# A change to a kernel

A Trainium2 kernel in raw Bass. Each change is traced through the code before it is run; then its result is given, and at the end why.

## The inputs

From the reference program:

~~~python
kernel_name = 'mk_perceiver_d2_seqx_r4_6d7c9e'
~~~

The reference program's inputs, by name, type and shape:

~~~text
x: float32 [1, 128, 256]
ctx_1024: float32 [1, 12544, 256]
mask_BxSxS2_ff1: float32 [1, 128, 12544]
L0_xattn_Wq: float32 [256, 256]
L0_xattn_bq: float32 [256]
L0_xattn_Wk: float32 [256, 256]
L0_xattn_bk: float32 [256]
L0_xattn_Wv: float32 [256, 256]
L0_xattn_bv: float32 [256]
L0_attn_ln1_w: float32 [256]
L0_attn_ln1_b: float32 [256]
L0_attn_q_w: float32 [64, 256]
L0_attn_q_b: float32 [64]
L0_attn_k_w: float32 [64, 256]
L0_attn_k_b: float32 [64]
L0_attn_v_w: float32 [256, 256]
L0_attn_v_b: float32 [256]
L0_attn_o_w: float32 [256, 256]
L0_attn_o_b: float32 [256]
L0_attn_ln2_w: float32 [256]
L0_attn_ln2_b: float32 [256]
L0_attn_f1_w: float32 [1024, 256]
L0_attn_f1_b: float32 [1024]
L0_attn_f2_w: float32 [256, 1024]
L0_attn_f2_b: float32 [256]
L0_ffn_w_gate: float32 [1024, 256]
L0_ffn_w_up: float32 [1024, 256]
L0_ffn_w_down: float32 [256, 1024]
L1_xattn_Wq: float32 [256, 256]
L1_xattn_bq: float32 [256]
L1_xattn_Wk: float32 [256, 256]
L1_xattn_bk: float32 [256]
L1_xattn_Wv: float32 [256, 256]
L1_xattn_bv: float32 [256]
L1_xattn_Wo: float32 [256, 256]
L1_xattn_bo: float32 [256]
L1_attn_time_decay: float32 [256]
L1_attn_time_first: float32 [256]
L1_attn_time_mix: float32 [256]
L1_attn_combined_mix: float32 [256]
L1_attn_Wk: float32 [256, 256]
L1_attn_Wv: float32 [256, 256]
L1_attn_Wr: float32 [256, 256]
L1_attn_Wo: float32 [256, 256]
L1_ffn_w1: float32 [1024, 256]
L1_ffn_conv_w: float32 [1024, 1, 3]
L1_ffn_conv_b: float32 [1024]
L1_ffn_w2: float32 [256, 1024]
~~~

## The kernel

This version passes the check below. Parts that the changes do not touch are left out, as marked.

~~~python
from contextlib import ExitStack
import concourse.bass as bass
from concourse import mybir
ALU = mybir.AluOpType
ACT = mybir.ActivationFunctionType
F32 = mybir.dt.float32
BF16 = mybir.dt.bfloat16
AX_X = mybir.AxisListType.X
P = 128
D = 256
DC = D // P
H = 16
HD = D // H
SK = 12544
TILES = 7
KB = TILES * P
NB = SK // KB
HALF = KB // 2
VW = 32
FF = 1024
FC = FF // P
FEAT = 64
QKV = 2 * FEAT + D
ROUND = 12582912.0
MASK_SCALE = 1e-4
# ... lines 26 to 29 left out
SPLIT = 3
SECOND_AT = 0
def perceiver(nc, a, out):
    with ExitStack() as ctx:
        def sb(name, shape, dt=F32):
            return ctx.enter_context(nc.sbuf_tensor(name, shape, dt))
        signals = {}
        def sig(name):
            if name not in signals:
                signals[name] = ctx.enter_context(nc.semaphore(name))
            return signals[name]
        ps_scores = ctx.enter_context(nc.psum_tensor("ps_scores", [P, 4, 512], F32))
        ps_max = ctx.enter_context(nc.psum_tensor("ps_max", [P, 2, 512], F32))
        ps_proj = ctx.enter_context(nc.psum_tensor("ps_proj", [P, 512], F32))
        ps_out = ctx.enter_context(nc.psum_tensor("ps_out", [P, 512], F32))
# ... lines 45 to 49 left out
        k_high = [sb(f"k_high{b}", [P, DC, KB], BF16) for b in range(2)]
        values = [sb(f"values{b}", [P, TILES, H, VW]) for b in range(2)]
        probs = sb("probs", [P, 4, 8 * P])
        q_pad = sb("q_pad", [P, DC, 2 * P])
        q_high = sb("q_high", [P, DC, 2, P], BF16)
        unread = sb("unread", [P, 2, HALF], BF16)
        tile_max = sb("tile_max", [P, H, 2])
# ... lines 57 to 62 left out
        acc = sb("acc", [P, H, HD + 1])
        rden = sb("rden", [P, H])
        ident = sb("ident", [P, P])
# ... lines 66 to 70 left out
        wk = [sb(f"wk{l}", [P, DC, D]) for l in range(2)]
        wv = [sb(f"wv{l}", [P, DC, D]) for l in range(2)]
# ... lines 73 to 79 stand in the diff
        stat = sb("stat", [P, 64])
# ... lines 81 to 87 stand in the diff
            at, got = 0, []
            for n in sizes:
                got.append(r[:, at:at + n])
                at += n
            assert at <= r.shape[1]
# ... lines 93 to 95 left out
        w_qkv, w_o, w_f1, w_f2, b_qkv, b_o, b_f2 = cut(room_w, [DC * QKV, DC * D, DC * FF, FC * D, QKV, D, D])
        w_qkv, w_o, w_f1, w_f2 = three(w_qkv), three(w_o), three(w_f1), three(w_f2, FC)
        w_kvro = cut(room_w, [4 * DC * D])[0].rearrange("p (w c n) -> p w c n", w=4, c=DC)
        qf, qz = cut(room_t, [D, 2 * D])
        a0, a1, z, feat, feat_e, feat_t, att, vone, tmp = cut(room_t, [D, D, QKV, P, P, DC * P, P, D + 2, D])
# ... lines 101 to 103 left out
        dd, ee = cut(masks, [4 * DC * P, 4 * DC * P])
        hp, hc, hs = [three(x, FC) for x in cut(masks, [FC * (P + 2), FC * P, FC * P])]
        hq, hqt = [x.bitcast(BF16) for x in cut(room_t, [FF // 2, FF // 2])]
        b_f1, conv_w, conv_b = small[:, 0:8], small[:, 8:32].rearrange("p (c w) -> p c w", c=FC), small[:, 32:40]
# ... lines 108 to 113 stand in the diff
        def w_stage(n):
            at = 2 * FF * n if n < 3 else 4 * DC * D + 2 * FF * (n - 3)
            return room_w[:, at:at + 2 * FF]
# ... lines 117 to 128 left out
        def is_split(m):
            return m in (NB, NB + 1)
# ... lines 131 to 154 left out
        def scores_in(T, half):
            if is_last(T // TILES) and T % TILES % 2 and half == 0:
                return ps_max[:, :, :]
            return ps_scores[:, 2 * half:2 * half + 2, :]
        def pair_bank(i):
            return (ps_scores[:, 0:2, :], ps_scores[:, 2:4, :], ps_max[:, :, :])[i % 3]
        def max_of(m, j):
            c, half, zz, g = j // 16, j // 8 % 2, j // 4 % 2, j % 4
# ... lines 163 to 168 stand in the diff
            return m < NB and (t == LAST_AT or m > 0 and t == SUMS_AT)
        def before_mask(m, t, count):
            return 0 if late_bank(m, t) else count if m == 0 or m >= NB else min(count, 1)
        LAST_AT, SUMS_AT, WEIGHTS_AT = 5, 1, 2
        def count_at(m, t):
            l, n = divmod(m, NB)
            own, now, ahead = (0, 0, 0), (0, 0, 0), (0, 0, 0)
            first, middle = SCORED_AT[l][t], WEIGHED_AT[l][t]
            if m == NB:
                own = (3, 3, 2) if t < SPLIT - 1 else own
                now = ((0, 0, 0), (0, 0, 0), (2, 2, 2), (2, 2, 2), (2, 2, 2), (2, 2, 2), (2, 0, 2))[t]
            elif m == NB + 1:
# ... lines 181 to 187 stand in the diff
                ahead = (0, 0, 2) if t == LAST_AT else (first, middle, 2) if t > LAST_AT else ahead
            return own, now, ahead
        MAXIMA, MAX_BANK, MAX_AFTER = {}, {}, {}
        for l in range(2):
            done = {NB * l: (2 * H, H)[l]}
            read = {bank: 2 * H * NB * l + (2 * H, H)[l] for bank in range(2)}
            turn_of = 0
            for m in range(NB * l, NB * (l + 1)):
                for t in range(TILES):
                    counts = count_at(m, t)
                    MAXIMA[m, t] = []
                    for k in range(3):
                        here = []
                        for to, count in zip((m, m + 1, m + 2), counts):
                            at = done.get(to, 0)
# ... lines 203 to 226 left out
        def max_bank(m, j):
            if m == 0:
                return (ps_max[:, j % 2, :], ps_scores[:, j % 2, :])[1 - j // 2 % 2]
            return (ps_max[:, 0, :], ps_max[:, 1, :], ps_proj)[MAX_BANK[m, j]]
# ... lines 231 to 252 left out
        def _(sp):
# ... lines 254 to 256 left out
            def row(dst, name, n, said):
                sp.dma_start(dst, a[name].rearrange("(o n) -> o n", o=1).to_broadcast([P, n])).then_inc(sig(said), 16)
# ... lines 259 to 293 left out
            for n in range(3):
                sp.dma_start(w_stage(n), a[W_NAMES[n]]).then_inc(sig(f"tern_loaded{n}"), 16)
# ... lines 296 to 298 left out
            for m in range(BLOCKS):
# ... lines 300 to 304 left out
                    load_ctx(m + 3)
                if m == 0:
# ... lines 307 to 316 stand in the diff
                    col(t_decay, "L1_attn_time_decay")
                    col(t_first, "L1_attn_time_first")
                    col(t_mix, "L1_attn_time_mix")
                    col(c_mix, "L1_attn_combined_mix")
                    sp.dma_start(wo[:, :, :], a["L1_xattn_Wo"]).then_inc(sig("consts"), 16)
                    row(bo[:, :], "L1_xattn_bo", D, "consts")
                if m == NB - 1:
                    sp.wait_ge(sig("tern_rounded"), 3 * 3 * PIECES)
                    for dst, name in ((w_qkv, "L0_attn_qkv_w"), (w_o, "L0_attn_o_w"), (w_f1, "L0_attn_f1_w"), (w_f2, "L0_attn_f2_w")):
                        sp.dma_start(dst, a[name]).then_inc(sig("mid_weights"), 16)
# ... lines 327 to 335 stand in the diff
                    for n in (3, 4):
                        sp.dma_start(w_stage(n), a[W_NAMES[n]]).then_inc(sig(f"tern_loaded{n}"), 16)
            sp.wait_ge(sig("result"), 1)
            sp.dma_start(out, xs[0][:, :]).then_inc(sig("stored"), 16)
            sp.wait_ge(sig("stored"), 16)
        @block.gpsimd
        def _(pool):
# ... lines 343 to 345 left out
            nc.gpsimd.memset(ident[:, :], 0.0).then_inc(sig("pool_fill"), 1)
# ... lines 347 to 362 left out
            def bias(m, part):
# ... lines 364 to 367 left out
            def ternary(i):
# ... lines 369 to 375 left out
                if step == 0:
                    ins = nc.gpsimd.tensor_scalar(w, w, w_scale[:, n:n + 1], -1.0, ALU.mult, ALU.max)
                elif step == 1:
                    ins = nc.gpsimd.tensor_scalar(w, w, 1.0, ROUND, ALU.min, ALU.add)
                else:
                    ins = nc.gpsimd.tensor_scalar(tern[n][:, cols], w, ROUND, None, ALU.subtract)
# ... lines 382 to 385 left out
                nc.gpsimd.tensor_copy(k_high[m % 2][:, c, :], k_full[m % 3][:, c, :]).then_inc(sig("k_high"), 1)
# ... lines 387 to 412 left out
            for m in range(BLOCKS):
# ... lines 414 to 418 left out
                for t in range(TILES):
# ... lines 420 to 431 left out
                    if l == 0 and n + 1 < NB and t in (4, 6):
                        bias(m + 1, t // 5)
                if n == NB - 1:
                    decay_sums(stage(m, TILES - 1))
# ... lines 436 to 441 stand in the diff
            pool.wait_ge(sig("mix_made"), 3)
# ... lines 443 to 458 left out
            for k in (0, 2):
                for c in range(len(CONV_SPLIT), FC):
# ... lines 461 to 463 left out
                    nc.gpsimd.tensor_tensor(hc[:, c, :], hc[:, c, :], xn[:, 0:P], ALU.add).then_inc(sig("pool_conv"), 1)
# ... lines 465 to 467 left out
        def _(act):
# ... lines 469 to 471 left out
            def ln_root(k):
                act.wait_ge(sig("ln_var"), k + 1 - int(k > 1))
                nc.scalar.activation(stat[:, 9:10], stat[:, 7:8], ACT.Sqrt, bias=ln_eps).then_inc(sig("ln_std"), 1)
            def ln_root_twice(k):
                act.wait_ge(sig("ln_var"), k + 1)
                nc.scalar.activation(stat[:, 31:32], stat[:, 7:8], ACT.Sqrt, bias=ln_eps2, scale=1.0 + LN_EPS).then_inc(sig("ln_std"), 1)
                nc.scalar.activation(stat[:, 9:10], stat[:, 7:8], ACT.Sqrt, bias=ln_eps).then_inc(sig("ln_std"), 1)
            def root_table():
                act.wait_ge(sig("ones_set"), 1)
                nc.scalar.activation(stat[:, 30:31], ones[:, 0:1], ACT.Sqrt).then_inc(sig("table_loaded"), 1)
# ... lines 482 to 487 stand in the diff
                nc.scalar.activation(tern[n][:, :], w_stage(n), ACT.Abs, accum_out=w_sum[:, n:n + 1]).then_inc(sig("abs_sums"), 1)
            def keys_out(m, j, bank=ps_proj):
# ... lines 490 to 495 left out
                nc.scalar.activation(k_full[m % 3][:, oc, cols], bank[:, 0:HALF], ACT.Identity,
                                     bias=bk[m // NB][:, oc:oc + 1]).then_inc(sig("k_copied"), 1)
            def values_out(m, u, bank=ps_proj):
                act.wait_ge(sig("v_ready"), PAIRS * m + u + 1)
                at = tiles_of(u)
                need("pv_done", TILES * (m - 2) + at.stop)
                nc.scalar.copy(values[m % 2][:, at, :, 0:HD],
                               bank[:, 0:D * (at.stop - at.start)].rearrange("p (t h d) -> p t h d", h=H, d=HD)).then_inc(sig("v_copied"), 1)
# ... lines 504 to 548 left out
            def between_out(*units):
                for u in units:
                    what, m, j = BETWEEN[u]
                    (keys_out if what == "k" else values_out)(m, j, between_bank(u))
            for l in range(2):
# ... lines 554 to 560 left out
                nc.scalar.activation(q_high[:, :, :, :].rearrange("p c z q -> p (c z q)"), ps_max[:, 1, :], ACT.Identity,
                                     scale=1.0 if l else MASK_SCALE).then_inc(sig("q_copied"), 1)
# ... lines 563 to 611 left out
                if l == 0:
                    root_table()
# ... lines 614 to 631 stand in the diff
                        nc.scalar.activation(three(gelu, FC)[:, c, :], ps_scores[:, c // 4, 128 * (c % 4):128 * (c % 4) + 128],
                                             ACT.Gelu, bias=b_f1[:, c:c + 1]).then_inc(sig("gelu_ready"), 1)
# ... lines 634 to 637 left out
                    nc.scalar.activation(stat[:, 30:31], ones[:, 0:1], ACT.Silu).then_inc(sig("table_loaded"), 1)
                    between_out(7, 8)
                    act.wait_ge(sig("xq_turned"), 1)
                    nc.scalar.copy(bigt.bitcast(BF16)[:, 0:D], ps_max[:, 0, :].bitcast(BF16)[:, 0:D]).then_inc(sig("xq_ready"), 1)
                    for half in range(2):
                        act.wait_ge(sig("gate_ready"), half + 1)
                        act.wait_ge(sig("scales_made"), 2)
                        nc.scalar.activation(gelu[:, 512 * half:512 * (half + 1)], ps_scores[:, half, :], ACT.Silu,
                                             scale=stat[:, 20:21]).then_inc(sig("silu_ready"), 1)
                    between_out(9, 10, 11)
# ... lines 648 to 654 stand in the diff
            act.wait_ge(sig("turned_copied"), 7)
            nc.scalar.activation(three(xm)[:, 1, :], three(rt)[:, 1, 1:P + 1], ACT.Identity, scale=t_mix[:, 1:2]).then_inc(sig("xm_begun"), 1)
# ... lines 657 to 659 left out
            nc.scalar.activation(num, ps_scores[:, 2, 0:D], ACT.Exp, scale=-1.0).then_inc(sig("r_exp"), 1)
# ... lines 661 to 665 left out
            nc.scalar.activation(stat[:, 30:31], ones[:, 0:1], ACT.Silu).then_inc(sig("table_loaded"), 1)
            act.wait_ge(sig("gq_turned"), 1)
            nc.scalar.copy(xn_t[:, :, :].rearrange("p c t -> p (c t)").bitcast(BF16)[:, 0:D], ps_max[:, 0, :].bitcast(BF16)[:, 0:D]).then_inc(sig("gq_ready"), 1)
            for c in CONV_SPLIT:
                act.wait_ge(sig("hidden_ready"), c // 4 + 1)
                nc.scalar.activation(hc[:, c, :], hp[:, c, 1:P + 1], ACT.Identity, scale=conv_w[:, c, 1:2],
                                     bias=conv_b[:, c:c + 1]).then_inc(sig("conv_first"), 1)
# ... lines 673 to 682 left out
        def _(dve):
            links = [0]
            def link(ins):
                links[0] += 1
                ins.then_inc(sig("dve_link"), 1)
                dve.wait_ge(sig("dve_link"), links[0])
            def note(ins):
                links[0] += 1
                ins.then_inc(sig("dve_link"), 1)
            def out_(ins, name, value=1):
                ins.then_inc(sig(name), 1)
                dve.wait_ge(sig(name), value)
# ... lines 695 to 698 left out
            def ln(k, src, dst, then):
                link(v.bn_stats(stat[:, 0:6], src))
                v.bn_aggr(stat[:, 6:8], stat[:, 0:6]).then_inc(sig("ln_var"), 1)
                dve.wait_ge(sig("ln_std"), k + 1)
                link(v.reciprocal(stat[:, 10:11], stat[:, 9:10]))
                ins = v.tensor_scalar(dst, src, stat[:, 6:7], stat[:, 10:11], ALU.subtract, ALU.mult)
                if then:
# ... lines 706 to 711 stand in the diff
                ins.then_inc(sig("ln_var"), 1)
                dve.wait_ge(sig("ln_var"), k)
# ... lines 714 to 727 stand in the diff
                link(v.tensor_scalar(big_tmp, src, stat[:, 15:16], ROUND, ALU.mult, ALU.add))
                return v.tensor_scalar(dst, big_tmp, ROUND + 127.0, ROUND, ALU.min, ALU.subtract)
            def quant_halves(src, dst, w, at, arrived, name):
# ... lines 731 to 733 left out
                dve.wait_ge(sig("dve_link"), links[0])
# ... lines 735 to 737 left out
                for half in range(2):
                    cols = slice(512 * half, 512 * (half + 1))
                    rounded(src(half), tmp_big(FF)[:, cols], dst[:, cols]).then_inc(sig(name), 1)
                note(v.tensor_scalar(stat[:, at:at + 1], stat[:, 13:14], 1.0 / 127.0, w_inv[:, w:w + 1], ALU.mult, ALU.mult))
                dve.wait_ge(sig("dve_link"), links[0])
            def tmp_big(width):
                return probs[:, 0, 0:width]
            def maximum(m, j):
                c, half, zz, g = max_of(m, j)
# ... lines 747 to 749 left out
                dve.wait_ge(sig("max_ready"), J + 1)
                if m < NB:
                    if j % 8 == 0 and j < 16:
                        dve.wait_ge(sig(f"mask_n_loaded{m % 2}"), m // 2 * 16 + 16)
                    need("max_free", J - 1)
# ... lines 755 to 761 stand in the diff
                if i == 0:
# ... lines 763 to 769 stand in the diff
                dve.wait_ge(sig("max_free"), 2 * H * of + (H if first else 2 * H))
                ins = v.tensor_reduce(block_max[:, :], tile_max[:, :, 0:1] if first else tile_max[:, :, :], AX_X, ALU.max)
                if m < NB:
                    link(ins)
                    ins = v.tensor_scalar(block_max[:, :], block_max[:, :], 1 / MASK_SCALE, -1 / MASK_SCALE, ALU.mult, ALU.add)
                ins.then_inc(c, 1)
# ... lines 776 to 787 left out
            def late_sums():
                for n in (3, 4):
                    dve.wait_ge(sig(f"tern_loaded{n}"), 16)
                    v.tensor_reduce(w_sum[:, n:n + 1], w_stage(n), AX_X, ALU.add, apply_absolute_value=True).then_inc(sig("late_sums"), 1)
# ... lines 792 to 826 left out
            hd = lambda t: t.rearrange("p (h d) -> p h d", h=H)
            for l in range(2):
# ... lines 829 to 841 stand in the diff
                if l == 0:
                    for j in range(2 * H):
                        maximum(0, j)
                else:
                    for i in range(H // 2):
                        pair_maximum(NB, i)
                chain(NB * l)
                for n in range(NB):
                    m = NB * l + n
                    for t in range(TILES):
# ... lines 852 to 859 left out
                        for k, j in behind_scores[early:]:
                            maximum(k, j)
# ... lines 862 to 869 stand in the diff
                            weight_scales(ps_proj[:, 0:2], slice(3, 5), "late_w_sums")
                            late_ternary(3)
# ... lines 872 to 883 left out
                            chain(chained(m, t))
# ... lines 885 to 891 stand in the diff
                    link(v.bn_stats(stat[:, 0:6], x1))
# ... lines 893 to 927 stand in the diff
                    link(v.tensor_tensor(x2, ps_proj[:, 0:D], tmp, ALU.add))
                    ln_quant(4, x2, bigq.bitcast(BF16)[:, 0:D], (0, 1), 20, "xq_made")
                    def gated(half):
                        cols = slice(512 * half, 512 * (half + 1))
                        dve.wait_ge(sig("gate_ready"), 3 + half)
                        dve.wait_ge(sig("silu_ready"), 1 + half)
                        link(v.scalar_tensor_tensor(out=big[:, cols], in0=ps_scores[:, 2 + half, :], scalar=stat[:, 21:22],
                                                    in1=gelu[:, cols], op0=ALU.mult, op1=ALU.mult))
                    quant_halves(lambda half: big[:, 512 * half:512 * (half + 1)], bigq.bitcast(BF16), 2, 22, gated, "hq_made")
# ... lines 937 to 945 stand in the diff
            v.memset(three(aa)[:, :, 0:1], 0.0).then_inc(sig("mix_made"), 1)
# ... lines 947 to 953 left out
            dve.wait_ge(sig("turned_copied"), 7)
            r3, xm3, kk3, uk3, pm3 = three(rt), three(xm), three(kk), three(uk), three(pmax)
            for c in range(DC):
                now, before, after = r3[:, c, 1:P + 1], r3[:, c, 0:P], r3[:, c, 2:P + 2]
# ... lines 958 to 962 left out
                ins = v.scalar_tensor_tensor(out=xm3[:, c, :], in0=(before, after)[c], scalar=c_mix[:, c:c + 1], in1=xm3[:, c, :],
                                             op0=ALU.mult, op1=ALU.add)
                ins.then_inc(sig("xm_ready"), 1)
# ... lines 966 to 1029 left out
        def _(pe):
            mm, tr = nc.tensor.matmul, nc.tensor.transpose
            def need(name, value):
                if value > 0:
                    pe.wait_ge(sig(name), value)
            def turn(src, dst):
                for c in range(DC):
                    last = tr(dst[:, P * c:P * (c + 1)], src[:, P * c:P * (c + 1)], ident[:, :])
                return last
            def project(dst, w, src=xn_t):
                for c in range(DC):
                    last = mm(dst, src[:, c, :], w[:, c, :], start=(c == 0), stop=(c == DC - 1))
                return last
            def ctx_ready(m):
                pe.wait_ge(sig(f"ctx_loaded{m % 3}"), (m // 3 + int(m % 3 > 0)) * 16)
            def values_in(m, u, bank=ps_proj):
                l, at = m // NB, tiles_of(u)
# ... lines 1047 to 1055 left out
            def keys_in(m, j, bank=ps_proj):
# ... lines 1057 to 1063 left out
                for c in range(DC):
                    last = mm(bank[:, 0:HALF], wk[l][:, c, P * oc:P * (oc + 1)], ctx_t[m % 3][:, c, HALF * half:HALF * (half + 1)],
                              start=(c == 0), stop=(c == DC - 1))
                last.then_inc(sig("k_ready"), 1)
# ... lines 1068 to 1075 stand in the diff
                    pe.wait_ge(sig("first_high"), 1 + j // (H // 2))
                elif j % H == 0:
                    pe.wait_ge(sig("k_high"), 2 * m + j // H)
# ... lines 1079 to 1084 left out
                else:
                    pe.wait_ge(sig("max_free"), MAX_AFTER[m, j])
                product(m, j, max_bank(m, j))
            def pair_maximum(m, i):
                if i == 0:
                    pe.wait_ge(sig("k_high"), 2 * m + 1)
# ... lines 1091 to 1095 left out
            def scores(m, t):
# ... lines 1097 to 1120 left out
                for g in range(4):
                    rows = slice(32 * g, 32 * (g + 1))
                    mm(banks[g], minus16[rows, :], max_rows[stage(m, t) % 2][rows, :], start=True, stop=True)
                for c in range(DC):
                    for g in range(4):
                        rows = slice(32 * g, 32 * (g + 1))
# ... lines 1127 to 1199 left out
            def idle_products(n, bank=ps_out):
                for _ in range(n):
                    mm(bank[:, 0:D], ident[:, :], wq[0][:, 0, :], start=True, stop=True)
# ... lines 1203 to 1207 left out
            for l in range(2):
# ... lines 1209 to 1255 left out
                for n in range(NB):
                    m = NB * l + n
                    for t in range(TILES):
# ... lines 1259 to 1276 left out
                        if (m, t) == (0, WEIGHTS_AT):
                            pe.wait_ge(sig("abs_sums"), 3)
                            mm(lent(m, t)[:, 0:3], ones[:, :], w_sum[:, 0:3], start=True, stop=True).then_inc(sig("w_sums"), 1)
                        if m == BLOCKS - 1 and t == LATE_AT:
                            proj_free(("w_scaled", 2))
                            pe.wait_ge(sig("late_sums"), 2)
# ... lines 1283 to 1289 stand in the diff
                    idle_products(2, ps_proj)
                weigh(NB * l + NB - 1, TILES - 1)
# ... lines 1292 to 1295 left out
                if l == 1:
                    idle_products(1, ps_max[:, 1, :])
                if l == 0:
                    between_in(0, 1, 2)
                pe.wait_ge(sig("acc_added"), STAGES_OF[l][1])
                if l == 0:
                    pe.wait_ge(sig("mid_weights"), 16 * 9)
# ... lines 1303 to 1308 stand in the diff
                    for n in range(2):
                        last = tr(ps_max[0:FEAT, 0, P * n:P * (n + 1)], feat[:, FEAT * n:FEAT * (n + 1)], ident[:, :])
                    last.then_inc(sig("feat_turned"), 1)
                    pe.wait_ge(sig("feat_t_ready"), 1)
                    mm(ps_proj[:, 0:P], feat_t[0:FEAT, P:2 * P], feat_t[0:FEAT, 0:P], start=True, stop=True).then_inc(sig("att_ready"), 1)
                    pe.wait_ge(sig("att_masked"), 1)
                    pe.wait_ge(sig("v_one"), 1)
                    mm(ps_proj[:, 0:D + 1], att, vone[:, 0:D + 1], start=True, stop=True).then_inc(sig("num_ready"), 1)
                    between_in(4)
# ... lines 1318 to 1328 stand in the diff
                                      start=(k == 0), stop=(k == DC - 1))
                        last.then_inc(sig("f1_ready"), 1)
# ... lines 1331 to 1351 left out
                    for half in range(2):
                        pe.wait_ge(sig("hq_made"), half + 1)
                        for c in range(4):
                            at = 512 * half + P * c
                            last = tr(hidden_bank(half)[:, P * c:P * (c + 1)], xq[:, at:at + P], ident16[:, :])
                        last.then_inc(sig("hq_turned"), 1)
                    for c in range(FC):
                        pe.wait_ge(sig("hq_ready"), c // 4 + 1)
                        last = mm(ps_proj[:, 0:D], bigt.bitcast(BF16)[:, P * c:P * (c + 1)], tern[2][:, D * c:D * (c + 1)],
                                  start=(c == 0), stop=(c == FC - 1))
                    last.then_inc(sig("down_ready"), 1)
                    between_in(12)
            idle_products(1)
# ... lines 1365 to 1370 stand in the diff
            turn(xn, ps_max[:, 1, :]).then_inc(sig("turned"), 1)
            idle_products(4)
# ... lines 1373 to 1384 left out
            mm(ps_proj[:, 0:D], three(num)[:, 1, :], w_kvro[:, 3, 1, :], start=False, stop=True).then_inc(sig("rwkv_ready"), 1)
# ... lines 1386 to 1390 left out
            pe.wait_ge(sig("scales_made"), 3)
            tr(ps_proj[:, 0:P], stat[:, 24:25].to_broadcast([P, P]), ident[:, :]).then_inc(sig("step_rows"), 1)
# ... lines 1393 to 1468 left out
~~~

## The check

Each version is built for the chip and then run in the instruction-level simulator with its race detector on. The run must end, and the outputs must be finite and agree with the reference within bounds. A version can fail by a data race, a semaphore race, a deadlock, NaN or inf, wrong values, a read of memory that it has not written, or a refusal by the build. The simulator fills memory that was never written with NaN and refuses most reads of bytes that still belong to an earlier tile.

## Change 1, to the kernel above

~~~diff
--- before.py
+++ after.py
@@ -73,7 +73,7 @@
         wo = sb("wo", [P, DC, D])
         bq = [sb(f"bq{l}", [P, D]) for l in range(2)]
         bk = [sb(f"bk{l}", [P, DC]) for l in range(2)]
-        bv = [sb(f"bv{l}", [P, D]) for l in range(2)]
+        bv = sb("bv", [P, D])
         bo = sb("bo", [P, D])
         tern = [sb(f"tern{n}", [P, 2 * FF], BF16) for n in range(5)]
         small = sb("small", [P, 96])
@@ -81,7 +81,6 @@
         xs = [sb(f"x{n}", [P, D]) for n in range(2)]
         xn = sb("xn", [P, D])
         xn_t = sb("xn_t", [P, DC, P])
-        lnw = sb("lnw", [P, 2, D])
         room_w = sb("room_w", [P, DC * QKV + DC * D + DC * FF + FC * D + QKV + 2 * D])
         room_t = sb("room_t", [P, 2600])
         def cut(r, sizes):
@@ -108,6 +107,7 @@
         t_decay, t_first, t_mix, c_mix = (small[:, 40 + 2 * n:42 + 2 * n] for n in range(4))
         one_mix, decay_t, first_t = (small[:, 48 + 2 * n:50 + 2 * n] for n in range(3))
         w_sum, w_mean, w_scale = small[:, 56:61], small[:, 61:66], small[:, 66:71]
+        ln1_w, ln1_b, ln2_w, ln2_b, bv_t = (small[:, 80 + 2 * n:82 + 2 * n] for n in range(5))
         w_inv, ln_eps, ln_eps2 = small[:, 71:76], small[:, 77:78], small[:, 78:79]
         step_row = probs[:, 2, 0:P]
         W_NAMES = ["L0_ffn_w_gate", "L0_ffn_w_up", "L0_ffn_w_down", "L1_ffn_w1", "L1_ffn_w2"]
@@ -163,6 +163,12 @@
             return (half, c, zz, g) if is_split(m) else (c, half, zz, g)
         SCORED_AT = ((2, 1, 2, 1, 2, 1, 1), (2, 2, 2, 2, 2, 2, 2))
         WEIGHED_AT = ((0, 2, 0, 2, 0, 2, 2), (0, 2, 0, 2, 0, 0, 0))
+        def max_keys(m, half):
+            cut = SPLIT * P if is_split(m) else HALF
+            return slice(cut, KB) if half else slice(0, cut)
+        def max_width(m, half):
+            keys = max_keys(m, half)
+            return slice(0, keys.stop - keys.start)
         def sums_turned_in(m, t):
             return in_stage(m, t) == SUMS_AT and stage(m, t) > STAGES_OF[m // NB][0]
         def late_bank(m, t):
@@ -181,7 +187,7 @@
                 own = (2, 2, 0) if t == 0 else own
                 now = ((0, 0, 2), (2, 2, 2), (2, 2, 2), (2, 2, 2), (2, 2, 2), (3, 3, 0), (0, 0, 0))[t]
             elif m == 0:
-                now = (2, 2, 2) if t < LAST_AT else (0, 2, 0) if t == LAST_AT else now
+                now = (1, 2, 2) if t == WEIGHTS_AT else (2, 2, 2) if t < LAST_AT else (1, 2, 0) if t == LAST_AT else now
             elif n + 1 < NB and t <= LAST_AT:
                 now = (first, middle, 2 if t < LAST_AT else 0)
             if n + 2 < NB and m != NB:
@@ -307,10 +313,11 @@
                     load_q_weights(1)
                     load_k_weights(1)
                     load_v_weights(1)
-                    row(bv[0][:, :], "L0_xattn_bv", D, "consts")
-                    row(bv[1][:, :], "L1_xattn_bv", D, "consts")
-                    row(lnw[:, 0, :], "L0_attn_ln1_w", D, "consts")
-                    row(lnw[:, 1, :], "L0_attn_ln1_b", D, "consts")
+                    row(bv[:, :], "L0_xattn_bv", D, "consts")
+                    for dst, name in ((ln1_w, "L0_attn_ln1_w"), (ln1_b, "L0_attn_ln1_b"), (ln2_w, "L0_attn_ln2_w"), (ln2_b, "L0_attn_ln2_b"),
+                                      (bv_t, "L1_xattn_bv")):
+                        for c in range(DC):
+                            sp.dma_start(dst[:, c:c + 1], a[name].rearrange("(c p o) -> c p o", c=DC, o=1)[c]).then_inc(sig("vectors"), 16)
                     col(b_f1, "L0_attn_f1_b")
                     col(conv_w, "L1_ffn_conv_w")
                     col(conv_b, "L1_ffn_conv_b")
@@ -327,9 +334,6 @@
                     for dst, at, n, name in ((b_qkv, 0, FEAT, "L0_attn_q_b"), (b_qkv, FEAT, FEAT, "L0_attn_k_b"),
                                              (b_qkv, 2 * FEAT, D, "L0_attn_v_b"), (b_o, 0, D, "L0_attn_o_b"), (b_f2, 0, D, "L0_attn_f2_b")):
                         row(dst[:, at:at + n], name, n, "mid_weights")
-                    sp.wait_ge(sig("ln1_applied"), 1)
-                    for n, name in enumerate(("L0_attn_ln2_w", "L0_attn_ln2_b")):
-                        row(lnw[:, n, :], name, D, "ln2_loaded")
                     sp.wait_ge(sig("mid_free"), 1)
                     for n, name in enumerate(("L1_attn_Wk", "L1_attn_Wv", "L1_attn_Wr", "L1_attn_Wo")):
                         sp.dma_start(w_kvro[:, n], a[name]).then_inc(sig("mid_weights"), 16)
@@ -436,6 +440,8 @@
                 if m == NB - 1:
                     for k in (NB, NB + 1):
                         for c in range(DC):
+                            if (k, c) == (NB, 0):
+                                pool.wait_ge(sig("ln1_applied"), 1)
                             if (k, c) == (NB + 1, 1):
                                 pool.wait_ge(sig("ln2_applied"), 1)
                             high(k, c)
@@ -482,6 +488,12 @@
             def turned(k, src, dst):
                 act.wait_ge(sig("turned"), k + 1)
                 nc.scalar.copy(dst, src).then_inc(sig("turned_copied"), 1)
+            def turned_scaled(k, w, b):
+                if k == 1:
+                    act.wait_ge(sig("vectors"), 16 * 5 * DC)
+                act.wait_ge(sig("turned"), k + 1)
+                nc.scalar.activation(xn_t[:, 1, :], ps_max[:, 0, P:2 * P], ACT.Identity, scale=w[:, 1:2] if w is not None else 1.0,
+                                     bias=b[:, 1:2]).then_inc(sig("turned_copied"), 1)
             def abs_sum(n):
                 act.wait_ge(sig(f"tern_loaded{n}"), 16)
                 act.wait_ge(sig("abs_sums"), n)
@@ -614,18 +626,18 @@
                     between_out(0)
                     ln_root_twice(1)
                     between_out(1)
-                    turned(1, ps_max[:, 0, 0:D], xn_t[:, :, :].rearrange("p c t -> p (c t)"))
+                    turned_scaled(1, ln1_w, ln1_b)
                     between_out(2)
                     act.wait_ge(sig("feat_min"), 1)
                     nc.scalar.activation(feat_e, feat_e, ACT.Exp).then_inc(sig("feat_exp"), 1)
-                    between_out(3)
                     act.wait_ge(sig("feat_turned"), 1)
                     nc.scalar.copy(feat_t[0:FEAT, :], ps_max[0:FEAT, 0, 0:D]).then_inc(sig("feat_t_ready"), 1)
+                    between_out(3)
                     turned(2, ps_max[:, 0, 0:D], xn_t[:, :, :].rearrange("p c t -> p (c t)"))
                     between_out(4)
                     ln_root(3)
                     between_out(5)
-                    turned(3, ps_max[:, 0, 0:D], xn_t[:, :, :].rearrange("p c t -> p (c t)"))
+                    turned_scaled(3, ln2_w, ln2_b)
                     between_out(6)
                     for c in range(FC):
                         act.wait_ge(sig("f1_ready"), 4 * (c // 4) + 4)
@@ -648,7 +660,7 @@
                     for half in range(2):
                         act.wait_ge(sig("hq_turned"), half + 1)
                         nc.scalar.copy(bigt.bitcast(BF16)[:, 512 * half:512 * (half + 1)], hidden_bank(half)).then_inc(sig("hq_ready"), 1)
-            turned(5, ps_max[:, 0, 0:D], xn_t[:, :, :].rearrange("p c t -> p (c t)"))
+            turned_scaled(5, None, bv_t)
             ln_root(6)
             act.wait_ge(sig("turned"), 7)
             nc.scalar.copy(three(rt)[:, :, 1:P + 1], ps_max[:, 1, 0:D].rearrange("p (c t) -> p c t", c=DC)).then_inc(sig("turned_copied"), 1)
@@ -706,6 +718,9 @@
                     out_(ins, then[0], then[1])
                 else:
                     link(ins)
+            def scaled(k, w, b):
+                dve.wait_ge(sig("turned"), k)
+                v.tensor_scalar(xn_t[:, 0, :], ps_max[:, 0, 0:P], w[:, 0:1] if w is not None else 1.0, b[:, 0:1], ALU.mult, ALU.add).then_inc(sig("first_scaled"), 1)
             def ln_quant(k, src, dst, wn, at, name):
                 link(v.bn_stats(stat[:, 0:6], src))
                 ins = v.bn_aggr(stat[:, 6:8], stat[:, 0:6])
@@ -714,14 +729,15 @@
                 link(v.tensor_scalar(xn[:, :], src, stat[:, 6:7], None, ALU.subtract))
                 note(v.tensor_reduce(stat[:, 12:13], xn[:, :], AX_X, ALU.max, apply_absolute_value=True))
                 dve.wait_ge(sig("ln_std"), k + 1)
+                dve.wait_ge(sig("dve_link"), links[0])
+                link(v.tensor_scalar(stat[:, 13:14], stat[:, 9:10], 1e-5, stat[:, 12:13], ALU.mult, ALU.max))
+                link(v.reciprocal(stat[:, 14:15], stat[:, 13:14]))
+                link(v.tensor_scalar(stat[:, 15:16], stat[:, 14:15], 127.0, None, ALU.mult))
+                rounded(xn[:, :], tmp_big(D), dst).then_inc(sig(name), 1)
                 link(v.reciprocal(stat[:, 10:11], stat[:, 9:10]))
-                link(v.tensor_scalar(stat[:, 13:14], stat[:, 12:13], stat[:, 10:11], 1e-5, ALU.mult, ALU.max))
-                link(v.reciprocal(stat[:, 14:15], stat[:, 13:14]))
-                link(v.tensor_scalar(stat[:, 15:16], stat[:, 14:15], 127.0, stat[:, 10:11], ALU.mult, ALU.mult))
-                rounded(xn[:, :], tmp_big(D), dst).then_inc(sig(name), 1)
+                link(v.tensor_scalar(stat[:, 33:34], stat[:, 13:14], 1.0 / 127.0, stat[:, 10:11], ALU.mult, ALU.mult))
                 for n, w in enumerate(wn):
-                    v.tensor_scalar(stat[:, at + n:at + n + 1], stat[:, 13:14], 1.0 / 127.0, w_inv[:, w:w + 1],
-                                    ALU.mult, ALU.mult).then_inc(sig("scales_made"), 1)
+                    v.tensor_scalar(stat[:, at + n:at + n + 1], stat[:, 33:34], w_inv[:, w:w + 1], None, ALU.mult).then_inc(sig("scales_made"), 1)
                 dve.wait_ge(sig(name), 1)
                 dve.wait_ge(sig("scales_made"), (2, 3)[k > 4])
             def rounded(src, big_tmp, dst):
@@ -755,7 +771,7 @@
                     ins = v.tensor_tensor_reduce(unread[:, j % 2, :], max_bank(m, j)[:, 0:HALF], mask_n[m % 2][:, HALF * half:HALF * (half + 1)],
                                                  1.0, -3e38, ALU.add, ALU.max, tile_max[:, h, half:half + 1])
                 else:
-                    ins = v.tensor_reduce(tile_max[:, h, half:half + 1], max_bank(m, j)[:, 0:HALF], AX_X, ALU.max)
+                    ins = v.tensor_reduce(tile_max[:, h, half:half + 1], max_bank(m, j)[:, max_width(m, half)], AX_X, ALU.max)
                 ins.then_inc(sig("max_free"), 1)
             def pair_maximum(m, i):
                 c, half, zz, g = max_of(m, 2 * i)
@@ -763,7 +779,7 @@
                     need("max_chain", 2 * stage(m))
                 dve.wait_ge(sig("max_ready"), 2 * H * m + 2 * i + 2)
                 v.tensor_reduce(tile_max[:, :, half].rearrange("p (c g z) -> p c g z", c=DC, z=2)[:, c, g:g + 2, zz],
-                                pair_bank(i)[:, :, 0:HALF], AX_X, ALU.max).then_inc(sig("max_free"), 2)
+                                pair_bank(i)[:, :, max_width(m, half)], AX_X, ALU.max).then_inc(sig("max_free"), 2)
             def chain(m):
                 c = sig("max_chain")
                 of, first = block_of(m)
@@ -829,13 +845,20 @@
                 x_in = xs[l]
                 ln(5 * l, x_in[:, :], xn[:, :], ("xn_ready", l + 1))
                 link(v.memset(qz, 0.0))
-                dve.wait_ge(sig(f"q_bias{l}"), 16)
+                dve.wait_ge(sig(("q_bias0", "q_bias_scaled")[l]), (16, 1)[l])
                 dve.wait_ge(sig("q_ready"), l + 1)
-                link(v.tensor_tensor(qf, ps_proj[:, 0:D], bq[l][:, :], ALU.add))
+                if l == 0:
+                    link(v.tensor_tensor(qf, ps_proj[:, 0:D], bq[l][:, :], ALU.add))
                 qz5 = qz.rearrange("p (y e z d) -> p y e z d", y=2, z=2, d=HD)
                 for zz in range(2):
-                    v.tensor_scalar(qz5[:, zz, :, zz, :], qf.rearrange("p (e z d) -> p e z d", z=2, d=HD)[:, :, zz, :],
-                                    HD ** -0.5, None, ALU.mult).then_inc(sig("qz_ready"), 1)
+                    def of_half(x):
+                        return x.rearrange("p (e z d) -> p e z d", z=2, d=HD)[:, :, zz, :]
+                    if l == 0:
+                        ins = v.tensor_scalar(qz5[:, zz, :, zz, :], of_half(qf), HD ** -0.5, None, ALU.mult)
+                    else:
+                        ins = v.scalar_tensor_tensor(out=qz5[:, zz, :, zz, :], in0=of_half(ps_proj[:, 0:D]), scalar=HD ** -0.5,
+                                                     in1=of_half(bq[1][:, :]), op0=ALU.mult, op1=ALU.add)
+                    ins.then_inc(sig("qz_ready"), 1)
                 dve.wait_ge(sig("wide_filled"), 2)
                 v.memset(acc[:, :, :], 0.0)
                 link(v.memset(run_max(NB * l - 1), -1e30))
@@ -862,8 +885,11 @@
                         if sums_turned_in(m, t) and is_last(m):
                             add_sums(stage(m, t) - 1)
                         if (m, t) == (BIAS_AT, 2):
-                            dve.wait_ge(sig("consts"), 16 * 13)
-                            note(v.tensor_tensor(xs[0][:, :], xs[0][:, :], bv[0][:, :], ALU.add))
+                            dve.wait_ge(sig("consts"), 16 * 10)
+                            dve.wait_ge(sig("vectors"), 16 * 5 * DC)
+                            note(v.tensor_tensor(xs[0][:, :], xs[0][:, :], bv[:, :], ALU.add))
+                            dve.wait_ge(sig("q_bias1"), 16)
+                            v.tensor_scalar(bq[1][:, :], bq[1][:, :], HD ** -0.5, None, ALU.mult).then_inc(sig("q_bias_scaled"), 1)
                         if m == BLOCKS - 1 and t == SUMS_AT:
                             late_sums()
                         if m == BLOCKS - 1 and t == LATE_AT:
@@ -885,7 +911,11 @@
                 add_sums(STAGES_OF[l][1] - 1)
                 dve.wait_ge(sig("acc_added"), STAGES_OF[l][1])
                 link(v.reciprocal(rden[:, :], acc[:, :, HD]))
-                link(v.tensor_tensor(hd(probs[:, 1, 0:D]), acc[:, :, 0:HD], rden[:, :].unsqueeze(2).to_broadcast([P, H, HD]), ALU.mult))
+                ins = v.tensor_tensor(hd(xn[:, :] if l else probs[:, 1, 0:D]), acc[:, :, 0:HD], rden[:, :].unsqueeze(2).to_broadcast([P, H, HD]), ALU.mult)
+                if l == 1:
+                    out_(ins, "ov_ready")
+                else:
+                    link(ins)
                 if l == 0:
                     x1, x2 = xs[1][:, :], xs[0][:, :]
                     link(v.tensor_tensor(x1, probs[:, 1, 0:D], x_in[:, :], ALU.add))
@@ -893,35 +923,31 @@
                     v.bn_aggr(stat[:, 6:8], stat[:, 0:6]).then_inc(sig("ln_var"), 1)
                     dve.wait_ge(sig("ln_std"), 2)
                     link(v.reciprocal(stat[:, 32:33], stat[:, 31:32]))
-                    link(v.tensor_scalar(xn[:, :], x1, stat[:, 6:7], stat[:, 32:33], ALU.subtract, ALU.mult))
-                    dve.wait_ge(sig("consts"), 16 * 13)
-                    link(v.tensor_tensor(xn[:, :], xn[:, :], lnw[:, 0, :], ALU.mult))
-                    out_(v.tensor_tensor(xn[:, :], xn[:, :], lnw[:, 1, :], ALU.add), "ln1_applied")
+                    out_(v.tensor_scalar(xn[:, :], x1, stat[:, 6:7], stat[:, 32:33], ALU.subtract, ALU.mult), "ln1_applied")
+                    scaled(2, ln1_w, ln1_b)
                     dve.wait_ge(sig("ln_std"), 3)
                     link(v.reciprocal(stat[:, 10:11], stat[:, 9:10]))
                     link(v.tensor_scalar(a0, x1, stat[:, 6:7], stat[:, 10:11], ALU.subtract, ALU.mult))
                     dve.wait_ge(sig("mid_weights"), 16 * 9)
                     dve.wait_ge(sig("qkv_ready"), 1)
-                    link(v.tensor_tensor(z, ps_proj[:, 0:QKV], b_qkv, ALU.add))
+                    link(v.tensor_tensor(z[:, 0:P], ps_proj[:, 0:P], b_qkv[:, 0:P], ALU.add))
                     out_(v.tensor_scalar(feat_e, z[:, 0:P], 0.0, None, ALU.min), "feat_min")
                     v.memset(vone[:, D:D + 1], 1.0)
-                    v.tensor_copy(vone[:, 0:D], z[:, 2 * FEAT:QKV]).then_inc(sig("v_one"), 1)
+                    v.tensor_tensor(vone[:, 0:D], ps_proj[:, 2 * FEAT:QKV], b_qkv[:, 2 * FEAT:QKV], ALU.add).then_inc(sig("v_one"), 1)
                     dve.wait_ge(sig("feat_exp"), 1)
                     out_(v.scalar_tensor_tensor(out=feat, in0=z[:, 0:P], scalar=0.0, in1=feat_e, op0=ALU.max, op1=ALU.add), "feat_ready")
                     dve.wait_ge(sig("att_ready"), 1)
                     dve.wait_ge(sig("idents"), 3)
                     out_(v.tensor_tensor(att, ps_proj[:, 0:P], causal[:, :], ALU.mult), "att_masked")
                     dve.wait_ge(sig("num_ready"), 1)
-                    link(v.tensor_scalar(stat[:, 16:17], ps_proj[:, D:D + 1], 1e-6, None, ALU.add))
+                    v.tensor_copy(tmp, ps_proj[:, 0:D]).then_inc(sig("lin_ready"), 1)
+                    out_(v.tensor_scalar(stat[:, 16:17], ps_proj[:, D:D + 1], 1e-6, None, ALU.add), "den_read")
                     link(v.reciprocal(stat[:, 17:18], stat[:, 16:17]))
-                    out_(v.tensor_scalar(tmp, ps_proj[:, 0:D], stat[:, 17:18], None, ALU.mult), "lin_ready")
                     link(v.tensor_tensor(a1, a0, b_o, ALU.add))
                     dve.wait_ge(sig("o_ready"), 1)
-                    link(v.tensor_tensor(a1, ps_proj[:, 0:D], a1, ALU.add))
-                    ln(3, a1, xn[:, :], None)
-                    dve.wait_ge(sig("ln2_loaded"), 32)
-                    link(v.tensor_tensor(xn[:, :], xn[:, :], lnw[:, 0, :], ALU.mult))
-                    out_(v.tensor_tensor(xn[:, :], xn[:, :], lnw[:, 1, :], ALU.add), "ln2_applied")
+                    link(v.scalar_tensor_tensor(out=a1, in0=ps_proj[:, 0:D], scalar=stat[:, 17:18], in1=a1, op0=ALU.mult, op1=ALU.add))
+                    ln(3, a1, xn[:, :], ("ln2_applied", 1))
+                    scaled(4, ln2_w, ln2_b)
                     link(v.tensor_tensor(tmp, a1, b_f2, ALU.add))
                     link(v.tensor_tensor(tmp, tmp, x1, ALU.add))
                     dve.wait_ge(sig("f2_ready"), 1)
@@ -937,9 +963,10 @@
                     dve.wait_ge(sig("down_ready"), 1)
                     out_(v.scalar_tensor_tensor(out=xs[1][:, :], in0=ps_proj[:, 0:D], scalar=stat[:, 22:23], in1=x2,
                                                 op0=ALU.mult, op1=ALU.add), "mid_free")
-            out_(v.tensor_tensor(xn[:, :], probs[:, 1, 0:D], bv[1][:, :], ALU.add), "ov_ready")
             x4, x5, x6 = xs[0][:, :], xs[1][:, :], xs[0][:, :]
-            link(v.tensor_tensor(x4, xs[1][:, :], bo[:, :], ALU.add))
+            note(v.tensor_tensor(x4, xs[1][:, :], bo[:, :], ALU.add))
+            scaled(6, None, bv_t)
+            dve.wait_ge(sig("dve_link"), links[0])
             v.memset(three(rt)[:, :, 0:1], 0.0)
             v.memset(three(rt)[:, :, P + 1:P + 2], 0.0)
             v.memset(three(pmax)[:, :, 0:1], -1e38)
@@ -1068,8 +1095,7 @@
             def product(m, j, bank):
                 c, half, zz, g = max_of(m, j)
                 rows = slice(32 * g, 32 * (g + 1))
-                mm(bank[:, 0:HALF], q_high[rows, c, zz, :],
-                   k_high[m % 2][rows, c, HALF * half:HALF * (half + 1)], start=True, stop=True).then_inc(sig("max_ready"), 1)
+                mm(bank[:, max_width(m, half)], q_high[rows, c, zz, :], k_high[m % 2][rows, c, max_keys(m, half)], start=True, stop=True).then_inc(sig("max_ready"), 1)
             def maximum(m, j):
                 J = 2 * H * m + j
                 if m == 0 and j in (0, H // 2):
@@ -1283,7 +1309,7 @@
                             mm(ps_proj[:, 0:2], ones[:, :], w_sum[:, 3:5], start=True, stop=True).then_inc(sig("late_w_sums"), 1)
                         projections(m, t)
                         if (m, t) == (NB, 0):
-                            idle_products(3)
+                            idle_products(1)
                         for k, j in ahead:
                             maximum(k, j)
                 if l == 0:
@@ -1303,6 +1329,7 @@
                     pe.wait_ge(sig("ln1_applied"), 1)
                     turn(xn, ps_max[:, 0, :]).then_inc(sig("turned"), 1)
                     pe.wait_ge(sig("turned_copied"), 2)
+                    pe.wait_ge(sig("first_scaled"), 1)
                     project(ps_proj[:, 0:QKV], w_qkv).then_inc(sig("qkv_ready"), 1)
                     between_in(3)
                     pe.wait_ge(sig("feat_ready"), 1)
@@ -1318,11 +1345,13 @@
                     pe.wait_ge(sig("lin_ready"), 1)
                     turn(tmp, ps_max[:, 0, :]).then_inc(sig("turned"), 1)
                     pe.wait_ge(sig("turned_copied"), 3)
+                    pe.wait_ge(sig("den_read"), 1)
                     project(ps_proj[:, 0:D], w_o).then_inc(sig("o_ready"), 1)
                     between_in(5, 6)
                     pe.wait_ge(sig("ln2_applied"), 1)
                     turn(xn, ps_max[:, 0, :]).then_inc(sig("turned"), 1)
                     pe.wait_ge(sig("turned_copied"), 4)
+                    pe.wait_ge(sig("first_scaled"), 2)
                     for c in range(FC):
                         for k in range(DC):
                             last = mm(ps_scores[:, c // 4, P * (c % 4):P * (c % 4 + 1)], w_f1[:, k, P * c:P * (c + 1)], xn_t[:, k, :],
@@ -1365,6 +1394,7 @@
             pe.wait_ge(sig("ov_ready"), 1)
             turn(xn, ps_max[:, 0, :]).then_inc(sig("turned"), 1)
             pe.wait_ge(sig("turned_copied"), 6)
+            pe.wait_ge(sig("first_scaled"), 3)
             project(ps_proj[:, 0:D], wo).then_inc(sig("wo_ready"), 1)
             idle_products(3)
             pe.wait_ge(sig("rn_ready"), 1)
~~~

### Trace

1. The diff, hunk by hunk.
 - `bv` becomes one [P, D] tile, `lnw` goes, and `small` columns 80..89 become five [P, 2] vectors.
 - `max_keys`/`max_width` are new. `count_at` for m == 0 changes.
 - SP's `consts` loads shrink, a `vectors` semaphore appears, and the `ln2_loaded` loads go.
 - Pool waits on `ln1_applied`.
 - ACT gains `turned_scaled`, and `between_out(3)` moves after the `feat_t` copy.
 - DVE gains `scaled` and reworks `ln_quant`, both maxima, q bias, the `bv` add, the l == 0 middle and the `xn` output.
 - PE alters `product` and idle counts, and gains waits on `first_scaled` and `den_read`.

2. Do the semaphore totals fit? `consts` had bv0, bv1, two lnw rows, b_f1, conv_w, conv_b, four t/c columns, wo and bo: 13. It now has one bv row, three, four, and two: 10. The printed wait is `16 * 10`. `vectors` has 5 names times DC = 2, so 10 DMAs and 160. Both waits use `16 * 5 * DC` = 160, the full total. Whether a left-out line waits for another `consts` total is not visible.

3. Do the new columns collide? `small` is 96 wide. Known names end at 76, then 77 and 78 hold the eps values. The new ones cover 80..89. The source `"(c p o) -> c p o"` indexed by c is [128, 1], matching `dst[:, c:c + 1]`. Feature 128c+p lands in partition p, as the transposed layout needs.

4. Are the key ranges right? For m in (NB, NB+1), half 0 is keys 0..384 and half 1 is 384..896, width 512, exactly one bank. Other blocks keep 448. The masked branch with `unread` of HALF columns only runs for m < NB, which is never split. `product` writes `max_width`, and both reductions read the same `max_width`, so no stale column is read. `high` copies all KB keys of a chunk, so 384..448 is present in either half. Tiles 0..2 are keys 0..383, so the first maximum covers its tiles, and the second chain reduces both columns of `tile_max`.

5. Does block 0 still feed 32 maxima forward? Before: 5 x 6 + 2 = 32. Now t = 0, 1, 3, 4 give 24, t = 2 gives 5, and t = 5 gives 3, again 32. Bank choice and `MAX_AFTER` are computed from the same counts in lines left out; PE and DVE both consume the bank choice, and PE alone `MAX_AFTER`. The odd count's effect on that code cannot be read here.

6. The q bias. DVE waits `q_bias1` 16, scales `bq[1]` in place and increments `q_bias_scaled`. At l == 1 it waits for 1. Then (q * s) + (b * s) equals the old (q + b) * s. Operands are one PSUM and one SBUF tensor, shape [P, 8, 16] each, which is legal. `ps_proj` is now read by both qz instructions. PE's reuse waits lie in left-out lines, presumably on `qz_ready`; that is open.

7. LayerNorm 1. PE waits `ln1_applied`, turns `xn` into `ps_max[:, 0]`, and `turned` reaches 2. ACT `turned_scaled(1)` waits 2 and writes `xn_t[:, 1]`; DVE `scaled(2)` waits 2 and writes `xn_t[:, 0]`. PE waits `turned_copied` 2 and `first_scaled` 1 before projecting. Later pairs: `turned` 4 with 4, 6 with 6; `first_scaled` 2 and 3. Is overwriting safe? ACT's `turned(2)` writes all of `xn_t` after `turned` 3, which PE issues after the projection and after `first_scaled` 1. DVE's `scaled(4)` follows `turned` 4, issued after `turned_copied` 3. Both hold.

8. Does the paired read conflict? ACT reads `ps_max[:, 0, P:2 * P]` while DVE reads `ps_max[:, 0, 0:P]`, released by the same count, with nothing between them. The Trainium skill's PSUM page says that two engines reading the same bank and quadrant together collide on silicon, disjoint columns included. As byte accesses they are two reads of disjoint columns, with no write, so a detector of data races by bytes sees nothing. Whether the check counts read against read is not shown. This stays as the main risk, three times over.

9. The value path. `z[:, 0:P]` is the only part written, and printed readers use only that part. `vone` reads `ps_proj[:, 2 * FEAT:QKV]`, columns 128..383. PE's `att` product writes that bank only after `feat_ready`, raised by a later DVE instruction, and after `feat_turned`/`feat_t_ready`. DVE is a strict FIFO that waits for `feat_exp` in between. Ordered.

10. The denominator. `tmp` copies the numerator and raises `lin_ready`; `stat[:, 16]` reads column D and raises `den_read`. PE waits `den_read` before overwriting `ps_proj`. Then `a1 = o * (1/den) + (a0 + b_o)`, correct since the division is per row and commutes with the projection. The reciprocal and `a1` are linked. The later `tmp` write follows `o_ready`, after PE's turn of `tmp`.

11. `ln_quant`. With deviation s and maximum M, stat13 = max(1e-5 s, M), so x * 127 / stat13 equals the old rounding input. stat33 = stat13 / 127 / s restores the old scale. Every read is behind `link` or a wait on `ln_var` or `ln_std`, and the wait on `links[0]` covers the noted reduction. No printed line uses stat33 otherwise.

12. Deadlock? Pool waits for `ln1_applied` before `high(NB, 0)`. That signal needs `acc_added`, the roots, and ACT's `between_out(0)`, whose PE input `between_in(0, 1, 2)` comes earlier; none prints a need for that copy. Moving `between_out(3)`: PE issues `between_in(3)` and then the feature turns without waiting on its evacuation in printed lines, and ACT reaches `feat_turned` first. No cycle. SP no longer waits on `ln1_applied`; `mid_free` still guards `room_w`.

13. The tail. At l == 1 `xn` holds the normalised attention and raises `ov_ready`. PE turns it, and `bv_t` is added per feature, with scale 1.0 or none. `x4` is noted and awaited through `links[0]`. PE waits `first_scaled` 3 before `project(..., wo)`.

14. Weighing: sums, counts and algebra all close. The riskiest new access is `scaled`'s read of `ps_max[:, 0, 0:P]` beside ACT's; its reuse is closed by `pe.wait_ge(sig("first_scaled"), 1)`, while a read-read bank conflict, if checked, would be class B. The unseen maxima schedule is the second risk. The forecast is a pass.

Verdict before the run: it passes the check (chance of passing: 70 in 100).

### Result

The version failed with a data race.

~~~text
PsumBankConflict: PSUM bank conflict (core 0): Activation READ(ps_max) and the earlier DVE READ(ps_max) both use PSUM bank 4, partitions 0-31, and nothing orders them: the earlier instruction is DVE instruction #1084 and engine Activation is only synchronized with DVE instructions through #1083.
Prior Instruction I-5426 : DVE TensorScalarPtr wait:S[turned]>=2 out=[dt.float32@xn_t_set:[[256, 128], [1, 128]]] in=[dt.float32@ps_max_set:[[1024, 128], [1, 128]], dt.float32@small_set+80:[[96, 128], [1, 1]], dt.float32@small_set+82:[[96, 128], [1, 1]]] op0=AluOpType.mult reverse0=False op1=AluOpType.add reverse1=False apply_transpose=False is_tensor_scalar_addr=False is_scalar_tensor_tensor=False is_tensor_tensor_scan=False negate_second_output=False  update:S[first_scaled]++1
Current Instruction I-2356 : ACT Activation wait:S[turned]>=2 out=[dt.float32@xn_t_set+128:[[256, 128], [1, 128]]] in=[dt.float32@ps_max_set+128:[[1024, 128], [1, 128]], dt.float32@small_set+83:[[96, 128], [1, 1]], dt.float32@small_set+81:[[96, 128], [1, 1]], 0] func=ActivationFunctionType.Identity  update:S[turned_copied]++1
~~~

## Trying a fix

Step 8 found this fault: DVE #1084, from `scaled`, and Activation I-2356, from `turned_scaled`, both wait only for `turned` >= 2 and read PSUM bank 4. A repair that keeps the split between the two engines must order all three pairs or put their reads on different banks; ACT waiting for `first_scaled` keeps the split work and covers each call.

~~~diff
--- before.py
+++ after.py
@@ -493,4 +493,5 @@
                     act.wait_ge(sig("vectors"), 16 * 5 * DC)
                 act.wait_ge(sig("turned"), k + 1)
+                act.wait_ge(sig("first_scaled"), (k + 1) // 2)
                 nc.scalar.activation(xn_t[:, 1, :], ps_max[:, 0, P:2 * P], ACT.Identity, scale=w[:, 1:2] if w is not None else 1.0,
                                      bias=b[:, 1:2]).then_inc(sig("turned_copied"), 1)
~~~

For k = 1, 3 and 5 the new wait asks for 1, 2 and 3, exactly the DVE increments made so far, so each ACT read follows its DVE partner. No printed `scaled` call waits for its ACT partner, so no cycle arises; the next increment needs a later turn that PE holds behind `turned_copied`. The remaining risk is a second fault in the unseen maxima schedule or in the reuse of `ps_proj` after the query. Chance of passing: 82 in 100.

The patched version passed the check.

The pass confirms that one wait in `turned_scaled` removes the reported conflict at all three pairs with no deadlock in this check; the patched version was not run on a chip. It cures the fault: each ACT read now follows its DVE partner. It gives up the overlap of the two reads and keeps the split. A wait for `turned_copied` in `scaled` would order the same pairs the other way, but that is not tested.

## Why change 1 failed

The Trainium skill's PSUM page settles the case: two engines may not be on one bank and 32-partition quadrant together, two reads and disjoint columns included. On a chip the page measured such ScalarE and VectorE reads raising `PSUM_COLLISION` and mostly returning wrong data; whether these short reads would overlap there is not shown. Before the change ACT alone copied the turned `ps_max[:, 0, 0:D]`, so each of these turned results had one reader.

The trace in hindsight. Step 8 found the exact pair and the rule and kept it as the main risk, yet it leaned on bytes: "two reads of disjoint columns, with no write, so a detector of data races by bytes sees nothing". The check also follows PSUM banks and reports such a conflict as a data race. The equal waits on `turned` and the index `ps_max[:, 0, ...]` in both reads already showed an unordered pair that the page forbids, so the verdict should have been a failure.

Step 14 rightly called the reuse closed by `pe.wait_ge(sig("first_scaled"), 1)`. That wait guards PE's read of `xn_t` and its reuse of the bank; it does not order these two reads, ACT's and DVE's.

To carry over. When a PSUM result that one engine evacuated is split between ScalarE and VectorE, check that the two reads use different banks or quadrants or that a semaphore orders them; disjoint columns and the absence of a write do not make them safe.
